# A change to a kernel

A Trainium2 kernel in raw Bass. Each change is traced through the code before it is run; then its result is given, and at the end why.

## The inputs

From the reference program:

~~~python
kernel_name = 'mk_vit_tower_d1_tok_img1024_r4_0c5a11'
~~~

The reference program's inputs, by name, type and shape:

~~~text
x: float32 [16, 3, 96, 96]
L0_tok_weight: float32 [256, 768]
L0_tok_class_token: float32 [1, 1, 256]
L0_tok_pos_embedding: float32 [1, 1, 256]
L0_attn_Wqkv: float32 [256, 768]
L0_attn_Wout: float32 [256, 256]
L0_attn_bout: float32 [256]
L0_ffn_w_q: float32 [256, 512]
L0_ffn_w_k: float32 [256, 512]
L0_ffn_w_gate: float32 [256, 64]
L0_ffn_value_experts: float32 [8, 8, 256, 64]
L0_ffn_output_experts: float32 [8, 8, 64, 256]
~~~

## The kernel

This version passes the check below. Parts that the changes do not touch are left out, as marked.

~~~python
from contextlib import ExitStack
import numpy as np
import concourse.bass as bass
from concourse import mybir
from concourse.alu_op_type import AluOpType as ALU
ACT = mybir.ActivationFunctionType
AX = mybir.AxisListType.X
F32 = mybir.dt.float32
F32R = mybir.dt.float32r
BF16 = mybir.dt.bfloat16
U8 = mybir.dt.uint8
P = 128
B, CH, IMG, PATCH = 16, 3, 96, 16
SIDE = IMG // PATCH
NPATCH = SIDE * SIDE
S = NPATCH + 1
D = 256
KC = D // P
DIN = PATCH * PATCH * CH
DC = DIN // P
T = B * S
GI = 3
G = -(-B // GI)
R = GI * S
RL = -(-R // 16) * 16
TP = G * R
NT = -(-T // P)
HALF = T // 2
NH1, DH1 = 16, 16
PAIRS = NH1 // 2
JP = 4
RT = 2
JS = JP // RT
BI = 4
NB = B // BI
# ... lines 36 to 41 stand in the diff
NMU = C2 * NE // MEU
NMR = 4
TI = [range(t * P // S, (min((t + 1) * P, T) - 1) // S + 1) for t in range(NT)]
TI_MAX = max(len(i) for i in TI)
TROWS = [min(P, T - t * P) for t in range(NT)]
ROUND = 12582912.0
Q_EPS = 1e-5
BIG = 3.0e38
# ... lines 50 to 55 left out
NCONST = _w
def shape_constants():
    c = np.zeros((P, NCONST), np.float32)
    def put(name, a):
        c[:a.shape[0], _C[name][0]:_C[name][0] + a.shape[1]] = a
    r = np.arange(P)
    put("ident", np.eye(P, dtype=np.float32))
    i = ((r % DH1) // 2).astype(np.float32)
    theta = np.power(np.float32(10000.0), np.float32(-2.0) * (i - np.float32(1.0)) / np.float32(DH1))
    ang = (np.arange(S, dtype=np.float32)[None, :] * theta[:, None].astype(np.float32)).astype(np.float32)
    put("cos", np.cos(ang))
    put("sin", np.sin(ang) * np.where(r % 2 == 0, -1.0, 1.0)[:, None].astype(np.float32))
# ... lines 68 to 77 stand in the diff
    rows = np.zeros((3, 2 * R), np.float32)
    rows[0, :R] = 1.0
    rows[1, :R] = np.arange(R) % S == 0
    rows[2, R:] = 1.0
    put("rowsel", rows)
    put("hsel", (np.arange(NH2 * NE)[:, None] // NE == np.arange(NH2)[None, :]).astype(np.float32))
    return c
def bcast(ap, axis, n):
    v = ap.unsqueeze(axis)
    shape = list(v.shape)
    shape[axis] = n
    return v.to_broadcast(shape)
def vit_block(nc, x, tokw, vecs, consts, wqkv, wout, w2, ve, oe, mask_rows, out):
    with ExitStack() as ctx:
        def sem(name):
            return ctx.enter_context(nc.semaphore(name))
        def sbuf(stack, name, shape, dt=F32, side="left"):
            return stack.enter_context(nc.sbuf_tensor(name, shape, dt, side=side))
        cst = sbuf(ctx, "cst", [P, NCONST])
# ... lines 97 to 113 left out
        xhat = sbuf(ctx, "xhat", [R, 2, D])
        first = ExitStack()
        proj = ExitStack()
        wqhi = sbuf(proj, "wqhi", [P, 5, KC, D], F32R, "right")
# ... lines 118 to 125 stand in the diff
        xp = sbuf(tok, "xp", [RL, G, DIN])
        sqjunk = sbuf(tok, "sqjunk", [R, 2, DIN])
        NQB = 3
        qb = sbuf(tok, "qb", [R, NQB, DIN], BF16)
        NQT = 4
        qT = sbuf(tok, "qT", [P, NQT, DC, R + 1], BF16)
        tw = sbuf(tok, "tw", [P, DC * D])
        tern = sbuf(tok, "tern", [P, DC * D], BF16)
        vrow = sbuf(tok, "vrow", [3, D])
        wqraw = sbuf(tok, "wqraw", [P, 5, KC, D])
# ... lines 136 to 141 left out
        iam = sbuf(tok, "iam", [R, G])
        qsc = sbuf(tok, "qsc", [R, G])
        dqs = sbuf(tok, "dqs", [R, G])
        tok.close()
# ... lines 146 to 160 stand in the diff
        first.close()
        last = ctx
        v2 = sbuf(last, "v2", [P, NT, NH2, DH2])
        x2hi = sbuf(ctx, "x2hi", [P, KC, TP], F32R)
        x2lo = sbuf(ctx, "x2lo", [P, KC, TP], F32R)
        h1T = sbuf(last, "h1T", [P, KC, TP])
        ez = sbuf(last, "ez", [P, NT, NH2 * NE])
        gate = sbuf(last, "gate", [P, NT, NH2, NE])
        gtop = sbuf(last, "gtop", [P, NT, NH2])
        geq = sbuf(last, "geq", [P, 2, NH2, NE])
        grk = sbuf(last, "grk", [P, 2, NH2])
        onehot = sbuf(last, "onehot", [P, NT, NH2, NE], U8)
        gm = sbuf(last, "gm", [P, NT, NH2, NE])
        gmThi = sbuf(last, "gmThi", [NH2 * NE, T], F32R)
# ... lines 175 to 190 stand in the diff
        def oe_units(name, n, dt):
            return [sbuf(last, f"{name}{u}", [P, OEU, D], dt) for u in n]
        late = range(NOE, NOR)
        oeraw, oehi, oelo = oe_units("oeraw", [1], F32), oe_units("oehi", late, F32R), oe_units("oelo", late, F32R)
        maskb = sbuf(last, "maskb", [P, NMR, MEU, T], BF16)
# ... lines 196 to 204 left out
        ps = ctx.enter_context(nc.psum_tensor("ps", [P, 8, 512], F32))
# ... lines 206 to 208 left out
        ve_in = [sem(f"ve_in{e}") for e in range(NVR)]
        oe_in = [sem(f"oe_in{e}") for e in range(NOR)]
        mask_out = sem("mask_out")
        mask_in = [sem(f"mask_in{w}") for w in range(NMR)]
# ... lines 213 to 222 stand in the diff
            a, b = _C[name]
            return cst[0:rows, a:b]
        def images(g):
            return min(GI, B - g * GI)
        def split3(pe, o, lhi, llo, rhi, rlo, start, stop):
# ... lines 228 to 240 stand in the diff
            return len([j for j in PJ[:n + 1] if j[0] == "v" or j[3] % 2 == 0])
        def rope_reads(n):
            return QSTEPS * len([j for j in PJ[:n - PJ[n][3] % 2] if j[0] == "qk" and j[3] % 2 == 0]) + 2
        QK2 = [(hf, c, kind) for hf in range(2) for c in range(C2) for kind in "kq"]
# ... lines 245 to 276 left out
        def _(sp):
# ... lines 278 to 280 left out
            sp.dma_start(cst[:, 0:P], consts[:, 0:P]).then_inc(ident_in, 16)
# ... lines 282 to 285 left out
            sp.dma_start(cst[:, P:], consts[:, P:]).then_inc(const_in, 16)
# ... lines 287 to 289 left out
            sp.dma_start(wqraw[:], wqkv).then_inc(wqkv_in, 16)
# ... lines 291 to 294 left out
            def ve_load(e):
                sp.wait_ge(sm["vehi_ready"], e - NVR + 1)
                sp.wait_ge(sm["velo_ready"], e - NVR + 1)
# ... lines 298 to 304 left out
            def mask_load(w):
                if w >= NMR:
                    sp.wait_ge(sm["glo_ready"], MEU * (w - NMR + 1))
                c, e = w * MEU // NE, w * MEU % NE
                for p_ in range(2):
                    r0 = (2 * c + p_) * NE + e
                    sp.dma_start(maskb[p_ * DH2:(p_ + 1) * DH2, w % NMR],
                                 bcast(mask_rows[r0:r0 + MEU], 0, DH2)).then_inc(mask_in[w % NMR], 16)
# ... lines 313 to 322 left out
            sp.wait_ge(sm["s2_ps"], G)
# ... lines 324 to 335 left out
                    sp.wait_ge(sm["out_ready"], 2 * m + hf + 1)
                    sp.dma_start(out[m, :, hf], yo[:, m, hf]).then_inc(out_done, 16)
            sp.wait_ge(out_done, 16 * 2 * KC)
        @block.gpsimd
# ... lines 340 to 345 stand in the diff
                pool.tensor_tensor(wqlo[:, b], wqraw[:, b], wqhi[:, b].bitcast(F32),
                                   ALU.subtract).then_inc(sm["wqlo_ready"], 1)
            for g in range(G):
                pool.wait_ge(sm["sq_done"], g + 1)
                s_ = slice(g, g + 1)
                pool.tensor_scalar(msq[:, s_], ssq[:, s_], 1.0 / DIN, 1e-6, ALU.mult, ALU.add).then_inc(sm["msq_ready"], 1)
# ... lines 352 to 354 left out
            pool.tensor_copy(gate_sel[:], bcast(cols("hsel", NH2 * NE), 2, DH2)).then_inc(sm["pool_setup"], 1)
            def w2_lo(n):
                pool.wait_ge(sm["w2hi_ready"], n + 1)
                part = slice(n % 2 * W2C // 2, (n % 2 + 1) * W2C // 2)
                pool.tensor_tensor(w2lo[:, n // 2, part], w2raw[:, n // 2, part], w2hi[:, n // 2, part].bitcast(F32),
                                   ALU.subtract).then_inc(sm["w2lo_ready"], 1)
# ... lines 361 to 365 left out
            rstd_of(0, 1)
            for g in range(G - 1):
                pool.wait_ge(sm["xhat_ready"], g + 1 if g + 2 < G else G)
# ... lines 369 to 374 stand in the diff
            for n in range(4):
                pool.wait_ge(sm["den_ps"], max(n - 1, 0) + 1)
                w2_lo(n)
            def ve_lo(e):
                if e >= NVR:
                    pool.wait_ge(sm["ve_ps"], NT * (e - NVR + 1))
                pool.wait_ge(sm["vehi_ready"], e + 1)
                pool.tensor_tensor(velo[:, e % NVR], veraw[:, e % NVR], vehi[:, e % NVR].bitcast(F32),
                                   ALU.subtract).then_inc(sm["velo_ready"], 1)
            for g in range(GI):
                rstd_of(1, g)
            pool.wait_ge(sm["x2lo_ready"], GI)
# ... lines 387 to 391 left out
            def less_max(g):
                k, n = g % 2, C2 * images(g)
                pool.wait_ge(sm["sc_ready"], g + 1)
                pool.tensor_tensor(sc[:, k, 0:n], sc[:, k, 0:n], bcast(mx2[:, k, 0:n], 2, S),
                                   ALU.subtract).then_inc(sm["sub_ready"], 1)
            def probabilities(g):
                k, ni = g % 2, images(g)
                n = C2 * ni
                pool.wait_ge(sm["rs_ready"], g + 1)
                pool.tensor_tensor(prob[:, :, g * R:g * R + ni * S].rearrange("p c (i s) -> p c i s", s=S),
                                   pe2[:, k, 0:n].rearrange("p (c i) s -> p c i s", c=C2),
                                   bcast(rs2[:, k, 0:n].rearrange("p (c i) -> p c i", c=C2), 3, S),
                                   ALU.mult).then_inc(sm["p2_ready"], 1)
# ... lines 405 to 408 left out
            for n in range(NJ):
# ... lines 410 to 417 left out
                if n >= LAST:
                    e, t, h0, h1 = JOBS[n]
                    m, hs = TROWS[t], slice(h0, h1)
                    pool.wait_ge(sm["sel_ready"], n - NT + 1)
                    pool.tensor_tensor(v2[0:m, t, hs], v2[0:m, t, hs], bcast(gtop[0:m, t, hs], 2, DH2),
                                       ALU.mult).then_inc(sm["v2_ready"], 1)
        @block.scalar
        def _(act):
# ... lines 426 to 431 left out
            def round_up(g):
                act.wait_ge(sm["qpar"], g + 1)
                act.activation(xp[0:R, g], xp[0:R, g], ACT.Copy, bias=ROUND,
                               scale=qsc[:, g:g + 1]).then_inc(sm["yround_ready"], 1)
            def quantised_T(g):
# ... lines 437 to 439 left out
                src = ps[:, g % 2, :].bitcast(BF16)[:, 0:DC * (R + 1)].rearrange("p (c t) -> p c t", c=DC)
                act.activation(qT[:, g % NQT, :, 0:R], src[:, :, 0:R], ACT.Copy).then_inc(sm["qT2_sb"], 1)
            def x1_hi(g):
                act.wait_ge(sm["x1T_ps"], g + 1)
                act.activation(x1hi[:, :, g * R:(g + 1) * R],
                               ps[:, 4 + g % 2, 0:KC * R].rearrange("p (c t) -> p c t", c=KC),
                               ACT.Copy).then_inc(sm["x1hi_ready"], 1)
            def wq_hi(b):
                act.wait_ge(wqkv_in, 16)
                act.activation(wqhi[:, b], wqraw[:, b], ACT.Copy).then_inc(sm["wqhi_ready"], 1)
            def w2_hi(n):
                part = slice(n % 2 * W2C // 2, (n % 2 + 1) * W2C // 2)
                act.wait_ge(w2_in, 16)
                act.activation(w2hi[:, n // 2, part], w2raw[:, n // 2, part], ACT.Copy).then_inc(sm["w2hi_ready"], 1)
            def proj_read(n):
                what, a, c, kind = PJ[n]
                if what == "qk" and kind % 2:
                    return
                act.wait_ge(sm["proj1_ps"], n + 1)
                if what == "qk":
# ... lines 460 to 478 stand in the diff
                act.activation(biasb[:], ps[0:R, 7, :].rearrange("p (a d) -> p a d", a=2),
                               ACT.Copy).then_inc(sm["bias_sb"], 1)
            square(0)
# ... lines 482 to 490 left out
            act.activation(tern[:], tw[:], ACT.Copy, bias=-ROUND).then_inc(sm["tern_ready"], 1)
# ... lines 492 to 505 left out
            wq_hi(3)
            x1_hi(1)
            wq_hi(4)
# ... lines 509 to 520 stand in the diff
                if kind == 1 and b >= 1:
# ... lines 522 to 528 stand in the diff
                        src = src.rearrange("p r (c x) -> p r c x", c=KC)
                        dst = ed[:, :, :, 2 * t:2 * t + 2].rearrange("p r c i j s -> p r c (i j s)")
                    act.activation(dst, src, ACT.Exp, scale=DH1 ** -0.5).then_inc(sm["exp_ready"], 1)
# ... lines 532 to 540 stand in the diff
                    act.wait_ge(sm["ve_ps"], NT * (e - NVR + 1))
                act.activation(vehi[:, e % NVR], veraw[:, e % NVR], ACT.Copy).then_inc(sm["vehi_ready"], 1)
            for b in range(NB):
                exps(b, 0)
# ... lines 545 to 547 left out
            def x2_hi(g):
                act.wait_ge(sm["x2T_ps"], g + 1)
                src = ps[:, 2 + g % 2, 0:2 * KC * R].rearrange("p (a c t) -> p a c t", a=2, c=KC)
                act.activation(h1T[:, :, g * R:(g + 1) * R], src[:, 1], ACT.Copy)
                act.activation(x2hi[:, :, g * R:(g + 1) * R], src[:, 0], ACT.Copy).then_inc(sm["x2hi_ready"], 1)
            def exp_gate(t):
                act.wait_ge(sm["gate_ps"], t + 1)
                act.activation(ez[0:TROWS[t], t], ps[0:TROWS[t], t % 2, 0:NH2 * NE], ACT.Exp,
                               scale=-1.0).then_inc(sm["ez_ready"], 1)
            def qk2_evac(n):
                hf, c, kind = QK2[n]
                act.wait_ge(sm["qk2_ps"], n + 1)
                src, col = ps[:, 4 + n % 4, 0:HALF], slice(hf * HALF, (hf + 1) * HALF)
# ... lines 561 to 570 stand in the diff
                elif kind == "gate":
                    exp_gate(n)
                elif kind == "qk":
                    qk2_evac(n)
            def first_expert(g):
                act.wait_ge(sm["ve_ps"], g + 1)
                act.activation(v2[0:TROWS[g], g].rearrange("p a b -> p (a b)"), ps[0:TROWS[g], 4 + g % 4, :],
                               ACT.Copy).then_inc(sm["sel0_ready"], 1)
            def exp2(g):
                act.wait_ge(sm["sub_ready"], g + 1)
                if g >= 2:
                    act.wait_ge(sm["p2_ready"], g - 1)
                n = C2 * images(g)
                act.activation(pe2[:, g % 2, 0:n], sc[:, g % 2, 0:n], ACT.Exp).then_inc(sm["e2_ready"], 1)
            def gmT_evac(g):
                act.wait_ge(sm["gmT_ps"], g + 1)
                act.activation(gmThi[:, g * P:g * P + TROWS[g]], ps[0:NH2 * NE, g % 2, 0:TROWS[g]],
                               ACT.Copy).then_inc(sm["gmThi_ready"], 1)
# ... lines 589 to 595 stand in the diff
                ins.then_inc(sm["ptb_ready"], 1)
            def oe_hi(u):
                act.wait_ge(oe_in[u % NOR], 16 * (u // NOR + 1))
                if u >= NOR:
                    act.wait_ge(sm["main_ps"], OEU * (u - NOR + 1))
                act.activation(oehi[u % NOR][:], oeraw[RAW[u]][:], ACT.Copy).then_inc(sm["oehi_ready"], 1)
# ... lines 602 to 605 left out
            for n in range(2 * C2):
                c, hf = n // 2, n % 2
                act.wait_ge(sm["gateb_ps"], n + 1)
                act.activation(gateb[:, c, hf * HALF:(hf + 1) * HALF], ps[:, hf, 0:HALF],
                               ACT.Copy).then_inc(sm["gateb_ready"], 1)
# ... lines 611 to 619 left out
            def oT_hi(c):
                act.wait_ge(sm["ot_ready"], c)
                if c >= 2:
                    act.wait_ge(sm["glo_ready"], (c - 1) * NE)
                act.activation(oT[:, c % 2, 0], ot[:], ACT.Copy).then_inc(sm["oThi_ready"], 1)
# ... lines 625 to 629 left out
        def _(dve):
            count = {}
            def step(name, ins):
                count[name] = count.get(name, 0) + 1
                ins.then_inc(sm[name], 1)
                dve.wait_ge(sm[name], count[name])
# ... lines 636 to 639 left out
            def quant_scales(groups):
                def each(op):
                    for g in groups:
                        op(slice(g, g + 1)).then_inc(sm["qchain"], 1)
# ... lines 644 to 649 left out
                for g in groups:
                    s_ = slice(g, g + 1)
                    dve.scalar_tensor_tensor(out=qsc[:, s_], in0=rrms[:, s_], scalar=127.0, in1=iam[:, s_],
                                             op0=ALU.mult, op1=ALU.mult).then_inc(sm["qpar"], 1)
# ... lines 654 to 693 left out
            dve.tensor_reduce(small[:, 0:1], tw[:], AX, ALU.add, apply_absolute_value=True).then_inc(sm["wabs"], 1)
# ... lines 695 to 699 left out
            dve.tensor_scalar(tw[:], tw[:], -1.0, ROUND, ALU.max, ALU.add).then_inc(sm["tern_pre"], 1)
# ... lines 701 to 709 left out
            dve.tensor_scalar(dqs[:], amc[:], small[0:R, 3:4], None, ALU.mult).then_inc(sm["dqs_ready"], 1)
# ... lines 711 to 731 left out
            def rope(hf, c, kinds=(0, 2)):
                im = slice(hf * B // 2, (hf + 1) * B // 2)
                def by_image(a):
                    return a.rearrange("p (i s) -> p i s", s=S)
                def many(ins):
                    ins.then_inc(sm["rope_t"], 1)
                    count["rope_t"] = count.get("rope_t", 0) + 1
                cos, sin = bcast(cols("cos"), 1, B // 2), bcast(cols("sin"), 1, B // 2)
                for kind in kinds:
                    n, w = PJ.index(("qk", hf, c, kind)), kind // 2
                    own, other = (by_image(ps[:, PJB[m], 0:HALF]) for m in (n, n + 1))
                    tmp, part = by_image(ropet[:, w]), by_image(ropex[:, w])
                    dve.wait_ge(sm["proj1_ps"], n + 2)
                    many(dve.tensor_tensor(part, other, sin, ALU.mult))
# ... lines 746 to 759 stand in the diff
            rope(1, 0)
            rope(1, 1, (0,))
            causal(0)
            rope(1, 1, (2,))
            dve.wait_ge(sm["proj1_ps"], NPJ)
            dve.memset(yT[:, :, T:TP], 0.0).then_inc(sm["yT_pad"], 1)
            def denominators(b):
# ... lines 767 to 769 left out
                dve.reciprocal(rden[:], ps[:, 5 + 2 * (b % 2), 0:UN * S]).then_inc(sm["rden_ready"], 1)
            def normalise(b):
                dve.wait_ge(sm["rden_ready"], b + 1)
                dve.wait_ge(sm["pv_ps"], b + 1)
                dve.tensor_tensor(yT[:, :, b * BI * S:(b + 1) * BI * S],
                                  ps[:, 4 + 2 * (b % 2), 0:UN * S].rearrange("p (c t) -> p c t", c=KC),
                                  rden[:].rearrange("p (c t) -> p c t", c=KC), ALU.mult).then_inc(sm["yT_ready"], 1)
# ... lines 777 to 814 left out
            def gates(tiles):
                m, n, w = TROWS[tiles[0]], len(tiles), slice(tiles[0], tiles[-1] + 1)
                dve.wait_ge(sm["ez_ready"], tiles[-1] + 1)
                def heads(a):
                    return a.rearrange("p t h e -> p (t h) e")
                z, gt, eq, hot = ez[0:m, w], heads(gate[0:m, w]), heads(geq[0:m, 0:n]), heads(onehot[0:m, w])
                top, first = gtop[0:m, w].rearrange("p t h -> p (t h)"), grk[0:m, 0:n].rearrange("p t h -> p (t h)")
# ... lines 822 to 825 left out
                step("gchain", dve.tensor_tensor(eq, eq, bcast(cols("rank", m), 1, n * NH2), ALU.mult))
                step("gchain", dve.tensor_reduce(first, eq, AX, ALU.max))
                step("gchain", dve.tensor_tensor(hot, eq, bcast(first, 2, NE), ALU.is_equal))
                dve.tensor_tensor(heads(gm[0:m, w]), hot, gt, ALU.mult).then_inc(sm["gm_ready"], 1)
            def row_max(g):
                k, n = g % 2, C2 * images(g)
# ... lines 832 to 839 stand in the diff
                dve.wait_ge(sm["e2_ready"], g + 1)
                if g >= 2:
                    dve.wait_ge(sm["p2_ready"], g - 1)
                step("schain", dve.tensor_reduce(sm2[:, k, 0:n], pe2[:, k, 0:n], AX, ALU.add))
                dve.reciprocal(rs2[:, k, 0:n], sm2[:, k, 0:n]).then_inc(sm["rs_ready"], 1)
# ... lines 845 to 851 left out
            def select(n):
                e, t, h0, h1 = JOBS[n]
                dve.wait_ge(sm["ve_ps"], n + 1)
                if e == 1:
                    dve.wait_ge(sm["sel0_ready"], t + 1)
                else:
                    dve.wait_ge(sm["sel_ready"], n - 2 * NT + 1)
                m = TROWS[t]
                dve.copy_predicated(v2[0:m, t, h0:h1], bcast(onehot[0:m, t, h0:h1, e], 2, DH2),
                                    ps[0:m, JBANK[n], 0:(h1 - h0) * DH2].rearrange("p (a b) -> p a b", b=DH2)).then_inc(
                    sm["sel_ready"], 1)
            def first_chunk(hf):
                col = slice(hf * HALF, (hf + 1) * HALF)
                dve.wait_ge(sm["pv0_ps"], hf + 1)
                if hf == 0:
                    dve.wait_ge(sm["gateb_ready"], 2 * C2)
                step("oT_hi", dve.tensor_tensor(ot[:, col], ps[:, 2 + hf, 0:HALF], gateb[:, 0, col], ALU.mult))
                step("oT_hi", dve.tensor_copy(oT[:, 0, 0, col], ot[:, col]))
                dve.wait_ge(mask_in[0], 32)
                dve.tensor_tensor(gx[:, 0, 0, hf], maskb[:, 0, 0, col], oT[:, 0, 0, col].bitcast(F32),
                                  ALU.mult).then_inc(sm["g_ready"], 1)
# ... lines 873 to 878 stand in the diff
                gate_halves(t)
            for n in range(NT, NJ):
                select(n)
                if n >= LAST + NT and n < LAST + NT + 2:
# ... lines 883 to 895 left out
            for k in range(1, C2 * NE):
                c, w = k // NE, k // MEU
                if k % NE == PV_AT + 3 and c + 1 < C2:
                    o = PVB[c + 1]
                    dve.wait_ge(sm["pv2_ps"], c + 1)
                    dve.tensor_tensor(by_half(ot[:]), ps[:, o:o + 2, 0:HALF], by_half(gateb[:, c + 1]),
                                      ALU.mult).then_inc(sm["ot_ready"], 1)
# ... lines 903 to 914 left out
                dve.tensor_tensor(gx[:, k % NGR].rearrange("p a b t -> p a (b t)"),
                                  bcast(maskb[:, w % NMR, k % MEU], 1, 2), oT[:, c % 2].bitcast(F32),
                                  ALU.mult).then_inc(sm["glo_ready"], 1)
            for m in range(KC):
                for hf in range(2):
                    dve.wait_ge(sm["acc_done"], 2 * m + hf + 1)
                    dve.tensor_tensor(yo[:, m, hf], ps[:, 2 * m + hf, 0:HALF], h1T[:, m, hf * HALF:(hf + 1) * HALF],
                                      ALU.add).then_inc(sm["out_ready"], 1)
        @block.tensor
        def _(pe):
# ... lines 925 to 935 left out
            def qT_there(g):
                pe.wait_ge(sm["qT2_sb"], g + 1)
            def turn_q(g):
# ... lines 939 to 943 left out
                dst = ps[:, g % 2, :].bitcast(BF16)
# ... lines 945 to 958 left out
            def turn_x(g):
                pe.wait_ge(sm["xhat_ready"], g + 1)
                if g >= 2:
                    pe.wait_ge(sm["x1lo_ready"], g - 1)
# ... lines 963 to 966 left out
            WB = (0, 2, 1, 3)
            def bank_free(m):
                if PJ[m][0] == "v" or PJ[m][3] % 2 == 0:
                    pe.wait_ge(sm["act_read"], act_reads(m))
                if PJ[m][0] == "qk":
                    pe.wait_ge(sm["rope_t"], rope_reads(m))
            def proj_job(n):
                what, a, c, kind = PJ[n]
                pe.wait_ge(sm["x1lo_ready"], GI if n < NEARLY else G)
                pe.wait_ge(sm["wqlo_ready"], WB[kind] + 1 if what == "qk" else 5)
# ... lines 977 to 980 left out
                elif PJB[n] >= 4:
                    pe.wait_ge(sm["x1lo_ready"], G)
# ... lines 983 to 986 left out
                if what == "qk":
                    for k in range(KC):
                        wb, tc, col = WB[kind], slice(a * HALF, (a + 1) * HALF), slice(c * P, (c + 1) * P)
# ... lines 990 to 1000 stand in the diff
                if what == "turn":
                    turn_q(n)
                elif what == "total":
# ... lines 1004 to 1010 left out
                else:
                    proj_job(n)
            for n in range(NSTART, NPJ):
# ... lines 1014 to 1019 stand in the diff
                    for n in range(NPJ):
                        if PJB[n] < 4 and n not in PJPREV:
                            bank_free(n)
                for t in range(2):
                    if b + kind:
                        pe.wait_ge(sm["exp_ready"], 4 * b + 2 * kind + t - 1)
                    for ii in range(2):
                        i = b * BI + 2 * t + ii
                        for c in range(KC):
# ... lines 1029 to 1037 stand in the diff
                    pe.wait_ge(sm["act_read"], act_reads(NPJ - 1))
                    pe.wait_ge(sm["rope_t"], rope_reads(NPJ - 1))
                if b >= 2:
                    pe.wait_ge(sm["yT_ready"], b - 1)
                for ii in range(BI):
                    if ii % 2 == 0:
                        pe.wait_ge(sm["en_ready"], 2 * b + ii // 2 + 1)
# ... lines 1045 to 1053 left out
            def denominators(b):
                pe.wait_ge(sm["exp_ready"], 4 * b + 4)
                if b < 2:
                    pe.wait_ge(sm["act_read"], act_reads(NPJ - 1))
                    pe.wait_ge(sm["rope_t"], rope_reads(NPJ - 1))
# ... lines 1059 to 1065 stand in the diff
                if g < NOP:
                    pe.wait_ge(wout_in, 16)
                    pe.wait_ge(sm["yT_ready"], NB - 1)
                else:
# ... lines 1070 to 1076 left out
            def turn_x2(g):
# ... lines 1078 to 1082 left out
                for a in range(2):
                    for c in range(KC):
                        src = (h[:, g] if a else xhat[:, g % 2])[:, c * P:(c + 1) * P]
# ... lines 1086 to 1112 left out
            def qk2_job(n):
                hf, c, kind = QK2[n]
# ... lines 1115 to 1120 left out
                else:
                    pe.wait_ge(sm["qk2_ready"], n - 3)
# ... lines 1123 to 1129 left out
            pe.wait_ge(sm["w2lo_ready"], 4)
# ... lines 1131 to 1140 left out
            def value_job(n):
                e, t, h0, h1 = JOBS[n]
                before = JPREV[n]
                if before < 0:
                    pe.wait_ge(sm["qk2_ready"], 4 * C2 - 4 + n + 1)
                elif before < NT:
                    pe.wait_ge(sm["sel0_ready"], before + 1)
                else:
                    pe.wait_ge(sm["sel_ready"], before - NT + 1)
                if t == 0:
                    pe.wait_ge(sm["velo_ready"], e + 1)
# ... lines 1152 to 1155 left out
                ins.then_inc(sm["ve_ps"], 1)
            def turn_gates(t):
# ... lines 1158 to 1163 left out
                pe.transpose(ps[0:NH2 * NE, t % 2, 0:m], gm[0:m, t].rearrange("p a b -> p (a b)"),
                             cst[0:m, 0:m]).then_inc(sm["gmT_ps"], 1)
            def gate_rows(n):
# ... lines 1167 to 1172 left out
                rows, col = gate_sel[:, 2 * c:2 * c + 2].rearrange("p a b -> p (a b)"), slice(hf * HALF, (hf + 1) * HALF)
                pe.matmul(ps[:, hf, 0:HALF], rows, gmTlo[:, col], start=True, stop=False)
                pe.matmul(ps[:, hf, 0:HALF], rows, gmThi[:, col], start=False, stop=True).then_inc(sm["gateb_ps"], 1)
            def scores2(g):
# ... lines 1177 to 1192 stand in the diff
                if t < 2:
                    pe.wait_ge(sm["gateb_ready"], 2 * C2)
                else:
# ... lines 1196 to 1203 stand in the diff
                for i in TI[t]:
                    kind = (i // (B // 2), t > 0 and i in TI[t - 1], t + 1 < NT and i in TI[t + 1])
                    if runs and runs[-1][0] == kind:
                        runs[-1][1].append(i)
                    else:
                        runs.append((kind, [i]))
# ... lines 1210 to 1217 left out
            def pair_attention(c):
                o = PVB[c]
                if c < 3:
                    pe.wait_ge(sm["sel_ready"], max(m for m in range(NJ) if JBANK[m] in (o, o + 1)) - NT + 1)
                else:
                    pe.wait_ge(sm["ot_ready"], c - 2)
# ... lines 1224 to 1226 left out
                ins.then_inc(sm["pv2_ps"], 1)
            def product(k, m, hf):
                u = k // OEU
                col = slice(m * P, (m + 1) * P)
                return split3(pe, ps[:, 2 * m + hf, 0:HALF], oehi[u % NOR][:, k % OEU, col], oelo[u % NOR][:, k % OEU, col],
                              gx[:, k % NGR, 0, hf], gx[:, k % NGR, 1, hf], k == 0, k == C2 * NE - 1)
            def first_product(hf):
                def operands(m):
                    return ps[:, 2 * m + hf, 0:HALF], slice(m * P, (m + 1) * P)
                if hf == 0:
                    pe.wait_ge(sm["oelo_ready"], 1)
                    pe.wait_ge(sm["ptb_ready"], NT)
                pe.wait_ge(sm["g_ready"], hf + 1)
                for m in range(KC):
                    o, col = operands(m)
                    pe.matmul(o, oelo[0][:, 0, col], gx[:, 0, 0, hf], start=True, stop=False)
                    pe.matmul(o, oehi[0][:, 0, col], gx[:, 0, 0, hf], start=False, stop=False)
                pe.wait_ge(sm["glo_ready" if hf else "g0_ready"], 1)
                for m in range(KC):
                    o, col = operands(m)
# ... lines 1247 to 1249 left out
            for n in range(NJ):
# ... lines 1251 to 1260 left out
                if n in (LAST + NT, LAST + NT + 1):
                    hf = n - LAST - NT
                    for t in range(half_tile + 1) if hf == 0 else range(half_tile + 1, NT):
                        pe.wait_ge(sm["v2_ready"], t + 1)
                        pe.wait_ge(sm["ptb_ready"], t + 1)
                        if t == 0:
                            pe.wait_ge(sm["sc_ready"], G)
                        ins = attend2(0, t, 2)
                    ins.then_inc(sm["pv0_ps"], 1)
# ... lines 1270 to 1273 left out
            for k in range(1, C2 * NE):
                pe.wait_ge(sm["oelo_ready"], k // OEU + 1)
                pe.wait_ge(sm["glo_ready"], k + 1)
# ... lines 1277 to 1285 left out
def kernel(**inputs):
# ... lines 1287 to 1290 left out
    rows = np.zeros((G * GI, S, DIN), np.float32)
    rows[:B, 1:] = patches
    rows = np.concatenate([rows.reshape(G, R, DIN), np.zeros((G, RL - R, DIN), np.float32)], 1)
    tokw = np.asarray(inputs["L0_tok_weight"]).T.reshape(DC, P, D).transpose(1, 0, 2).reshape(P, DC * D)
    vecs = np.concatenate([np.asarray(inputs["L0_tok_pos_embedding"]).reshape(1, D),
                           np.asarray(inputs["L0_tok_class_token"]).reshape(1, D),
                           np.asarray(inputs["L0_attn_bout"]).reshape(1, D)])
# ... lines 1298 to 1304 stand in the diff
    ve = np.asarray(inputs["L0_ffn_value_experts"]).transpose(0, 2, 1, 3)
    ve = ve.reshape(NE, KC, P, NH2 * DH2).transpose(0, 2, 1, 3)
    oe = np.asarray(inputs["L0_ffn_output_experts"]).reshape(NE, C2, 2 * DH2, D).transpose(1, 0, 2, 3)
    oe = oe.reshape(C2, NE // OEU, OEU, P, D).transpose(0, 1, 3, 2, 4).reshape(NOU, P, OEU, D)
    arrays = {"x_rows": rows, "tok_weight": tokw, "vectors": vecs, "constants": shape_constants(),
              "w_qkv": wqkv, "w_out": wout, "w_qkgate": w2, "value_w": ve, "output_w": oe}
# ... lines 1311 to 1319 left out
~~~

## The check

Each version is built for the chip and then run in the instruction-level simulator with its race detector on. The run must end, and the outputs must be finite and agree with the reference within bounds. A version can fail by a data race, a semaphore race, a deadlock, NaN or inf, wrong values, a read of memory that it has not written, or a refusal by the build. The simulator fills memory that was never written with NaN and refuses most reads of bytes that still belong to an earlier tile. The race detector takes semaphore waits and drains, with what follows from them, as order. Queue order serves between TensorE's matmuls and transposes, except in the row-tile case below; on another engine it does not order a compute instruction's write after an earlier compute instruction's read, whatever the distance. It also counts as data races, when nothing orders them, two engines on one PSUM bank and 32-partition quadrant, reads included; two matmuls from different row tiles of one tiling mode into one bank and quadrant; and two Pool instructions in which different Q7 cores both read or both write the same 16 partitions, the cores being counted from each operand's start partition. A wait on an engine's compute instruction covers its earlier compute instructions. Most reads of SBUF or PSUM bytes last written under another tensor's name are refused, padding included.

## Change 1, to the kernel above

~~~diff
--- before.py
+++ after.py
@@ -36,6 +36,7 @@
 UN = KC * BI
 NH2, DH2, NE = 8, 64, 8
 C2 = NH2 // 2
+QR = DH2 + S
 OEU = 4
 NOU = C2 * NE // OEU
 MEU = 2
@@ -68,10 +69,11 @@
     scale2 = DH2 ** -0.5
     put("par", np.stack([(r // DH1) % 2 == 0, (r // DH1) % 2 == 1, (r < DH2) * scale2, (r >= DH2) * scale2]
                     + [r // 32 % JS == j for j in range(JS)], 1))
-    r2, k2 = np.arange(2 * S), np.arange(S)
-    put("keep", ((r2 % S)[:, None] <= k2[None, :]).astype(np.float32))
-    put("cbias", np.where(k2[None, :] > (r2 % S)[:, None], -BIG, 0.0).astype(np.float32))
-    put("blk2", ((r2 // S)[:, None] == np.arange(32)[None, :] // DH1).astype(np.float32))
+    k2 = np.arange(S)
+    key = r % DH2
+    put("keep", ((key < S)[:, None] & (key[:, None] <= k2[None, :])).astype(np.float32))
+    put("cbias", np.where((k2[None, :] > (r % DH2)[:, None]) & (r % DH2 < S)[:, None], -BIG, 0.0).astype(np.float32))
+    put("blk2", ((key < S)[:, None] & ((r // DH2)[:, None] == np.arange(32)[None, :] // DH1)).astype(np.float32))
     put("blk", np.concatenate([(t * P + r)[:, None] // S == t * P // S + np.arange(TI_MAX)[None, :]
                                for t in range(NT)], 1).astype(np.float32))
     put("rank", np.tile(np.arange(NE, 0, -1, dtype=np.float32), (P, 1)))
@@ -118,8 +120,8 @@
         wqlo = sbuf(proj, "wqlo", [P, 5, KC, D], F32R, "right")
         x1hi = sbuf(proj, "x1hi", [P, KC, TP], F32R, "right")
         x1lo = sbuf(proj, "x1lo", [P, KC, TP], F32R, "right")
-        x1hi2 = sbuf(proj, "x1hi2", [P, KC, B, 2, S], F32R, "right")
-        x1lo2 = sbuf(proj, "x1lo2", [P, KC, B, 2, S], F32R, "right")
+        x1hi2 = sbuf(proj, "x1hi2", [P, KC, B, DH2], F32R, "right")
+        x1lo2 = sbuf(proj, "x1lo2", [P, KC, B, DH2], F32R, "right")
         wo = sbuf(first, "wo", [P, KC, D])
         biasb = sbuf(first, "biasb", [R, 2, D])
         tok = ExitStack()
@@ -146,15 +148,15 @@
         ropet = sbuf(first, "ropet", [P, 2, HALF])
         ropex = sbuf(first, "ropex", [P, 2, HALF])
         qun = sbuf(first, "qun", [P, KC, B, JS, S])
-        kun = sbuf(first, "kun", [P, KC, B, 2, S])
+        kun = sbuf(first, "kun", [P, KC, B, QR])
         qrot = sbuf(first, "qrot", [P, KC, B, JS, S])
-        krot = sbuf(first, "krot", [P, KC, B, 2, S])
-        vblk = sbuf(first, "vblk", [2 * S, B, PAIRS, 2, DH1])
+        krot = sbuf(first, "krot", [P, KC, B, QR])
+        vblk = sbuf(first, "vblk", [QR, B, PAIRS, 2, DH1])
         w2raw = sbuf(first, "w2raw", [P, KC, W2C])
         proj.close()
         soft = ExitStack()
-        en = sbuf(soft, "en", [2 * S, 2, 2, RT, KC, 2, JS, S], F32, "right")
-        ed = sbuf(soft, "ed", [2 * S, RT, KC, BI, JS, S], F32, "right")
+        en = sbuf(soft, "en", [QR, 2, 2, RT, KC, 2, JS, S], F32, "right")
+        ed = sbuf(soft, "ed", [QR, RT, KC, BI, JS, S], F32, "right")
         rden = sbuf(soft, "rden", [P, UN * S], F32, "right")
         yT = sbuf(soft, "yT", [P, KC, TP], F32, "right")
         soft.close()
@@ -175,16 +177,16 @@
         gmTlo = sbuf(last, "gmTlo", [NH2 * NE, T], F32R)
         maskT = sbuf(last, "maskT", [NH2 * NE, T], BF16)
         gateb = sbuf(last, "gateb", [P, C2, T])
-        sc = sbuf(last, "sc", [2 * S, 2, C2 * GI, S])
-        pe2 = sbuf(last, "pe2", [2 * S, 2, C2 * GI, S])
-        mx2 = sbuf(last, "mx2", [2 * S, 2, C2 * GI])
-        sm2 = sbuf(last, "sm2", [2 * S, 2, C2 * GI])
-        rs2 = sbuf(last, "rs2", [2 * S, 2, C2 * GI])
-        prob = sbuf(last, "prob", [2 * S, C2, T])
+        sc = sbuf(last, "sc", [QR, 2, C2 * GI, S])
+        pe2 = sbuf(last, "pe2", [QR, 2, C2 * GI, S])
+        mx2 = sbuf(last, "mx2", [QR, 2, C2 * GI])
+        sm2 = sbuf(last, "sm2", [QR, 2, C2 * GI])
+        rs2 = sbuf(last, "rs2", [QR, 2, C2 * GI])
+        prob = sbuf(last, "prob", [QR, C2, T])
         ptb = sbuf(last, "ptb", [P, NT, NH2, TI_MAX, S])
         yo = sbuf(last, "yo", [P, KC, 2, HALF])
         qk = ExitStack()
-        q2 = sbuf(qk, "q2", [P, C2, B, 2, S])
+        q2 = sbuf(qk, "q2", [P, C2, T])
         k2 = sbuf(qk, "k2", [P, C2, T])
         qk.close()
         NOR, NOE = 4, 2
@@ -213,10 +215,10 @@
         out_done = sem("out_done")
         names = """pool_setup ident_ready bias_ps bias_sb wabs tot_ps wscale clip_t tern_pre tern_ready sq_done msq_ready rrms_ready
             qpar dqs_ready amaxed yround_ready qb_ready qT_ps proj_ps h0_ready lnv_ready rstd_ready xhat_ready x1T_ps x1hi_ready
-            x1lo_ready x1_twice wqhi_ready wqlo_ready w2hi_ready w2lo_ready act_read rope_t proj1_ps qT2_sb
+            x1lo_ready x1_apart apart_zero keys_zero vblk_zero wqhi_ready wqlo_ready w2hi_ready w2lo_ready act_read rope_t proj1_ps qT2_sb
             s_ps exp_ready en_ready pv_ps den_ps rden_ready yT_ready yT_pad op_ps h0b_ready h1_ready x2T_ps x2hi_ready
             x2lo_ready qk2_ps qk2_ready gate_ps ez_ready gchain gm_ready gmT_ps gmThi_ready gmTlo_ready maskT_ready gateb_ps gateb_ready
-            s2_ps sc_ready sub_ready e2_ready schain rs_ready p2_ready pt_ps pv0_ps g0_ready pv2_ps ot_ready glo_ready ptb_ready vehi_ready velo_ready ve_ps sel0_ready sel_ready
+            s2_ps sc_ready sub_ready e2_ready schain sc_zero rs_ready p2_ready pt_ps pv0_ps g0_ready pv2_ps ot_ready glo_ready ptb_ready vehi_ready velo_ready ve_ps sel0_ready sel_ready
             v2_ready oT_hi oThi_ready oTlo_ready g_ready main_ps oehi_ready oelo_ready acc_done out_ready qchain lnchain""".split()
         sm = {n: sem(n) for n in names}
         def cols(name, rows=P):
@@ -228,13 +230,14 @@
             pe.matmul(o, llo, rhi, start=start, stop=False)
             pe.matmul(o, lhi, rlo, start=False, stop=False)
             return pe.matmul(o, lhi, rhi, start=False, stop=stop)
-        NV = B // 2
+        NVI = 4
+        NV = B // NVI
         def qk_set(hf, c):
             return [("qk", hf, c, kind) for kind in range(4)]
         PJ = qk_set(0, 0) + qk_set(0, 1) + [("v", m, 0, 0) for m in range(NV // 2)] + qk_set(1, 0)
         PJ += [("v", m, 0, 0) for m in range(NV // 2, NV)] + qk_set(1, 1)
         NPJ, NEARLY = len(PJ), KC * 4
-        PJB = [6, 7, 0, 1] + [2, 3, 4, 5] + [6, 7, 0, 1] + [2, 3, 4, 5] + [6, 7, 0, 1] + [6, 7, 4, 5]
+        PJB = [6, 7, 0, 1] + [2, 3, 4, 5] + [6, 7] + [0, 1, 2, 3] + [4, 5] + [6, 7, 4, 5]
         PJPREV = [max([m for m in range(n) if PJB[m] == PJB[n]], default=-1) for n in range(NPJ)]
         QSTEPS = 5
         def act_reads(n):
@@ -340,6 +343,8 @@
         def _(pool):
             pool.memset(ones[:], 1.0).then_inc(sm["pool_setup"], 1)
             pool.memset(half_neg[:], -0.5).then_inc(sm["pool_setup"], 1)
+            for apart in (x1hi2, x1lo2):
+                pool.memset(apart[:, :, :, S:].bitcast(F32), 0.0).then_inc(sm["apart_zero"], 1)
             pool.wait_ge(sm["pool_setup"], 2)
             def qkv_lo(b):
                 pool.wait_ge(sm["wqhi_ready"], b + 1)
@@ -369,6 +374,10 @@
                 qkv_lo(g)
                 if g + 2 < G:
                     rstd_of(0, g + 2)
+            pool.wait_ge(sm["wqlo_ready"], 5)
+            pool.memset(vblk[:].rearrange("p i h a b -> p (i h a b)"), 0.0).then_inc(sm["vblk_zero"], 1)
+            for keys in (kun, krot):
+                pool.memset(keys[:, :, :, S:DH2], 0.0).then_inc(sm["keys_zero"], 1)
             pool.wait_ge(sm["x1lo_ready"], G)
             for g in range(G):
                 pool.tensor_tensor(h[:, g], h[:, g], biasb[:, 1], ALU.add).then_inc(sm["h0b_ready"], 1)
@@ -460,19 +469,18 @@
                     if n == 0:
                         act.wait_ge(sm["qb_ready"], G)
                     im = slice(a * B // 2, (a + 1) * B // 2)
-                    dst, par = (kun, 0) if kind else (qun, 4)
                     src = ps[:, PJB[n], 0:HALF].rearrange("p (i s) -> p i s", s=S)
                     for j in range(2):
-                        ins = act.activation(dst[:, c, im, j], src, ACT.Copy,
-                                             scale=cols("par")[:, par + j:par + j + 1])
+                        dst = kun[:, c, im, DH2 * j:DH2 * j + S] if kind else qun[:, c, im, j]
+                        ins = act.activation(dst, src, ACT.Copy, scale=cols("par")[:, (0 if kind else 4) + j:][:, 0:1])
                 else:
                     if a == 0:
-                        act.wait_ge(sm["wqlo_ready"], 5)
-                    src = ps[0:2 * S, PJB[n], :].rearrange("p (h a b) -> p h a b", a=2, b=DH1)
-                    dst = vblk[:, 2 * a:2 * a + 2].rearrange("p i h a b -> p (i h) a b")
-                    for p_ in range(2):
-                        ins = act.activation(dst[:, :, p_], src[:, :, p_], ACT.Copy,
-                                             scale=cols("blk2", 2 * S)[:, DH1 * p_:DH1 * p_ + 1])
+                        act.wait_ge(sm["vblk_zero"], 1)
+                    for ii in range(2):
+                        src = ps[DH2 * ii:DH2 * ii + S, PJB[n], :].rearrange("p (i a x) -> p i a x", a=2, x=P)
+                        for p_ in range(2):
+                            dst = vblk[DH2 * p_:DH2 * p_ + S, NVI * a + ii:NVI * (a + 1):2, :, p_]
+                            ins = act.activation(dst, src[:, :, p_].rearrange("p i (h d) -> p i h d", d=DH1), ACT.Copy)
                 ins.then_inc(sm["act_read"], 1)
             def bias_rows():
                 act.wait_ge(sm["bias_ps"], 1)
@@ -509,12 +517,11 @@
             for g in range(2, G):
                 x1_hi(g)
                 w2_hi(g - 2)
-            def x1_pairs(hf):
+            def x1_apart(hf):
                 tc, im = slice(hf * HALF, (hf + 1) * HALF), slice(hf * B // 2, (hf + 1) * B // 2)
-                for once, twice in ((x1hi, x1hi2), (x1lo, x1lo2)):
+                for once, apart in ((x1hi, x1hi2), (x1lo, x1lo2)):
                     src = once[:, :, tc].bitcast(F32).rearrange("p c (i s) -> p c i s", s=S)
-                    for p_ in range(2):
-                        act.activation(twice[:, :, im, p_], src, ACT.Copy).then_inc(sm["x1_twice"], 1)
+                    act.activation(apart[:, :, im, 0:S], src, ACT.Copy).then_inc(sm["x1_apart"], 1)
             def exps(b, kind):
                 if kind == 0 and b >= 2:
                     act.wait_ge(sm["pv_ps"], b - 1)
@@ -522,7 +529,7 @@
                     act.wait_ge(sm["den_ps"], b)
                 for t in range(2):
                     act.wait_ge(sm["s_ps"], 4 * b + 2 * kind + t + 1)
-                    src = ps[0:2 * S, 2 * t:2 * t + 2, 0:KC * 2 * JS * S]
+                    src = ps[0:QR, 2 * t:2 * t + 2, 0:KC * 2 * JS * S]
                     if kind == 0:
                         dst = en[:, b % 2, t].rearrange("p r c i j s -> p r (c i j s)")
                     else:
@@ -532,9 +539,9 @@
             for n in range(NPJ):
                 proj_read(n)
                 if n == 2:
-                    x1_pairs(0)
+                    x1_apart(0)
                 elif n == 6:
-                    x1_pairs(1)
+                    x1_apart(1)
             def ve_hi(e):
                 act.wait_ge(ve_in[e % NVR], 16 * (e // NVR + 1))
                 if e >= NVR:
@@ -561,10 +568,7 @@
                 if kind == "k":
                     act.activation(k2[:, c, col], src, ACT.Copy).then_inc(sm["qk2_ready"], 1)
                 else:
-                    for p_ in range(2):
-                        ins = act.activation(q2[:, c, 8 * hf:8 * hf + 8, p_], src.rearrange("p (i s) -> p i s", s=S),
-                                             ACT.Copy, scale=cols("par")[:, 2 + p_:3 + p_])
-                    ins.then_inc(sm["qk2_ready"], 1)
+                    act.activation(q2[:, c, col], src, ACT.Copy, scale=DH2 ** -0.5).then_inc(sm["qk2_ready"], 1)
             for kind, n in D_ORDER:
                 if kind == "turn":
                     x2_hi(n)
@@ -589,7 +593,7 @@
             def spread_p(t):
                 m = TROWS[t]
                 act.wait_ge(sm["pt_ps"], t + 1)
-                src = ps[0:m, t % 2, 0:NH2 * S].rearrange("p (h s) -> p h s", h=NH2)
+                src = ps[0:m, t % 2, :].rearrange("p (h s) -> p h s", h=NH2)[:, :, 0:S]
                 for j in range(len(TI[t])):
                     ins = act.activation(ptb[0:m, t, :, j], src, ACT.Copy,
                                          scale=cols("blk", m)[:, t * TI_MAX + j:t * TI_MAX + j + 1])
@@ -746,14 +750,14 @@
                     dve.wait_ge(sm["act_read"], act_reads(n))
                     step("rope_t", dve.tensor_tensor(tmp, own, cos, ALU.mult))
                     step("rope_t", dve.tensor_tensor(tmp, tmp, part, ALU.add))
-                    dst, par = (krot, 0) if kind else (qrot, 4)
                     for j in range(2):
-                        many(dve.tensor_scalar(dst[:, c, im, j], tmp, cols("par")[:, par + j:par + j + 1], None, ALU.mult))
+                        dst = krot[:, c, im, DH2 * j:DH2 * j + S] if kind else qrot[:, c, im, j]
+                        many(dve.tensor_scalar(dst, tmp, cols("par")[:, (0 if kind else 4) + j:][:, 0:1], None, ALU.mult))
             def causal(b):
                 for t in range(2):
                     dve.wait_ge(sm["exp_ready"], 4 * b + t + 1)
                     v = en[:, b % 2, t].rearrange("p r c i j s -> p (r c i j) s")
-                    dve.tensor_tensor(v, v, bcast(cols("keep", 2 * S), 1, 2 * KC * JP),
+                    dve.tensor_tensor(v, v, bcast(cols("keep", QR), 1, 2 * KC * JP),
                                       ALU.mult).then_inc(sm["en_ready"], 1)
             rope(0, 0)
             rope(0, 1)
@@ -832,8 +836,10 @@
                 dve.wait_ge(sm["s2_ps"], g + 1)
                 if g >= 2:
                     dve.wait_ge(sm["e2_ready"], g - 1)
-                src = ps[0:2 * S, 2 + g % 2, 0:n * S].rearrange("p (u s) -> p u s", s=S)
-                step("schain", dve.tensor_tensor(sc[:, k, 0:n], src, bcast(cols("cbias", 2 * S), 1, n), ALU.add))
+                for p_ in range(2):
+                    rows = slice(DH2 * p_, DH2 * p_ + S)
+                    src = ps[rows, 2 + p_, 0:n * S].rearrange("p (u s) -> p u s", s=S)
+                    step("schain", dve.tensor_tensor(sc[rows, k, 0:n], src, bcast(cols("cbias")[rows], 1, n), ALU.add))
                 dve.tensor_reduce(mx2[:, k, 0:n], sc[:, k, 0:n], AX, ALU.max).then_inc(sm["sc_ready"], 1)
             def row_sum(g):
                 k, n = g % 2, C2 * images(g)
@@ -873,6 +879,7 @@
                 step("oT_hi", dve.tensor_tensor(oT[:, 0, 1, col], ot[:, col], oT[:, 0, 0, col].bitcast(F32), ALU.subtract))
                 dve.tensor_tensor(gx[:, 0, 1, hf], maskb[:, 0, 0, col], oT[:, 0, 1, col].bitcast(F32),
                                   ALU.mult).then_inc(sm["glo_ready" if hf else "g0_ready"], 1)
+            step("sc_zero", dve.memset(sc[:].rearrange("p a u s -> p (a u s)"), 0.0))
             for tiles in GATES:
                 gates(tiles)
             for t in range(NT):
@@ -990,11 +997,13 @@
                         ins = split3(pe, ps[:, PJB[n], 0:HALF], wqhi[:, wb, k, col], wqlo[:, wb, k, col],
                                      x1hi[:, k, tc], x1lo[:, k, tc], k == 0, k == KC - 1)
                 else:
-                    pe.wait_ge(sm["x1_twice"], 4 * (2 * a * 2 // B + 1))
-                    for ii in range(2):
+                    pe.wait_ge(sm["apart_zero"], 2)
+                    pe.wait_ge(sm["x1_apart"], 2 * (a * NVI * 2 // B + 1))
+                    for ii in range(NVI // 2):
+                        i = NVI * a + 2 * ii
                         for k in range(KC):
-                            xh, xl = (x[:, k, 2 * a + ii].rearrange("p a s -> p (a s)") for x in (x1hi2, x1lo2))
-                            ins = split3(pe, ps[0:2 * S, PJB[n], ii * D:(ii + 1) * D], xh, xl,
+                            xh, xl = (x[:, k, i:i + 2].rearrange("p i s -> p (i s)")[:, 0:QR] for x in (x1hi2, x1lo2))
+                            ins = split3(pe, ps[0:QR, PJB[n], ii * D:(ii + 1) * D], xh, xl,
                                          wqhi[:, 4, k], wqlo[:, 4, k], k == 0, k == KC - 1)
                 ins.then_inc(sm["proj1_ps"], 1)
             for what, n in START:
@@ -1014,6 +1023,7 @@
                 proj_job(n)
             def scores(b, kind):
                 late = b * BI * 2 // B + 1
+                pe.wait_ge(sm["keys_zero"], 2)
                 pe.wait_ge(sm["rope_t"], 2 * QSTEPS * KC * late)
                 pe.wait_ge(sm["act_read"], act_reads(PJ.index(("qk", late - 1, KC - 1, 2))))
                 if b == kind == 0:
@@ -1029,9 +1039,9 @@
                             o = (c * 2 + ii) * JS * S
                             for r in range(RT):
                                 rows = slice(r * P // RT, (r + 1) * P // RT)
-                                key = (kun if kind else krot)[rows, c, i].rearrange("p a b -> p (a b)")
+                                key = (kun if kind else krot)[rows, c, i]
                                 qry = (qun if kind else qrot)[rows, c, i].rearrange("p a b -> p (a b)")
-                                ins = pe.matmul(ps[0:2 * S, 2 * t + r, o:o + JS * S], key, qry, start=True, stop=True)
+                                ins = pe.matmul(ps[0:QR, 2 * t + r, o:o + JS * S], key, qry, start=True, stop=True)
                     ins.then_inc(sm["s_ps"], 1)
             def attend(b):
                 if b < 2:
@@ -1059,7 +1069,7 @@
                 if b >= 2:
                     pe.wait_ge(sm["yT_ready"], b - 1)
                 for j in range(JP):
-                    ins = pe.matmul(ps[32 * j:32 * j + 32, 5 + 2 * (b % 2), 0:UN * S], cols("blk2", 2 * S),
+                    ins = pe.matmul(ps[32 * j:32 * j + 32, 5 + 2 * (b % 2), 0:UN * S], cols("blk2", QR),
                                     ed[:, j // JS, :, :, j % JS], start=True, stop=True)
                 ins.then_inc(sm["den_ps"], 1)
             def out_proj(g):
@@ -1177,16 +1187,18 @@
                 if g < 2:
                     pe.wait_ge(sm["x2lo_ready"], G)
                     pe.wait_ge(sm["qk2_ready"], 4 * C2)
-                else:
-                    pe.wait_ge(sm["sc_ready"], g - 1)
+                if g:
+                    pe.wait_ge(sm["sc_ready"], g)
                 ni = images(g)
                 for c in range(C2):
                     for ii in range(ni):
                         i = g * GI + ii
                         tc = slice(i * S, (i + 1) * S)
                         u = c * ni + ii
-                        ins = pe.matmul(ps[0:2 * S, 2 + g % 2, u * S:(u + 1) * S], q2[:, c, i].rearrange("p a b -> p (a b)"), k2[:, c, tc],
-                                        start=True, stop=True)
+                        for p_ in range(2):
+                            rows = slice(DH2 * p_, DH2 * (p_ + 1))
+                            ins = pe.matmul(ps[DH2 * p_:DH2 * p_ + S, 2 + p_, u * S:(u + 1) * S], q2[rows, c, tc], k2[rows, c, tc],
+                                            start=True, stop=True)
                 ins.then_inc(sm["s2_ps"], 1)
             def turn_p(t):
                 pe.wait_ge(sm["p2_ready"], TILE_G[t] + 1)
@@ -1196,8 +1208,8 @@
                     pe.wait_ge(sm["ptb_ready"], t - 1)
                 m = TROWS[t]
                 for c in range(C2):
-                    ins = pe.transpose(ps[0:m, t % 2, c * 2 * S:(c + 1) * 2 * S], prob[:, c, t * P:t * P + m],
-                                       cst[0:2 * S, 0:2 * S])
+                    ins = pe.transpose(ps[0:m, t % 2, c * P:c * P + QR], prob[:, c, t * P:t * P + m],
+                                       cst[0:QR, 0:QR])
                 ins.then_inc(sm["pt_ps"], 1)
             def attend2(c, t, o):
                 m, runs = TROWS[t], []
@@ -1298,7 +1310,8 @@
     w = np.asarray(inputs["L0_attn_Wqkv"])
     wq, wk, wv = w[:, :D], w[:, D:2 * D], w[:, 2 * D:]
     swap = np.arange(D) ^ 1
-    wqkv = np.stack([wq, wk, wq[:, swap], wk[:, swap], wv], 1).reshape(KC, P, 5, D).transpose(1, 2, 0, 3)
+    heads = wv.reshape(D, NH1 // 2, 2, DH1).transpose(0, 2, 1, 3).reshape(D, D)
+    wqkv = np.stack([wq, wk, wq[:, swap], wk[:, swap], heads], 1).reshape(KC, P, 5, D).transpose(1, 2, 0, 3)
     wout = np.asarray(inputs["L0_attn_Wout"]).reshape(KC, P, D).transpose(1, 0, 2)
     w2 = np.concatenate([np.asarray(inputs["L0_ffn_w_q"]), np.asarray(inputs["L0_ffn_w_k"]),
                          np.asarray(inputs["L0_ffn_w_gate"])], 1).reshape(KC, P, -1).transpose(1, 0, 2)
~~~

### Trace

1. Hunks in order.
- `QR = 64 + 37 = 101`; `keep`, `cbias`, `blk2` rebuilt on `r % 64`.
- `x1hi2`/`x1lo2` become `[P,2,16,64]`; `kun`/`krot` `[P,2,16,101]`; `vblk`, `en`, `ed`, `sc`, `pe2`, `mx2`, `sm2`, `rs2`, `prob` get 101 partitions; `q2` becomes `[P,4,592]`.
- New semaphores `x1_apart`, `apart_zero`, `keys_zero`, `vblk_zero`, `sc_zero`.
- `NVI = 4`, `NV = 4`, new `PJB` of 20 entries.
- Pool: memsets of the `x1hi2`/`x1lo2` gaps, of `vblk`, of the key gaps.
- Scalar: `proj_read`, `x1_apart`, `exps`, `qk2_evac`, `spread_p`.
- Vector: `rope`, `causal`, `row_max` on banks 2 and 3, the `sc` memset.
- Tensor: v jobs, `scores`, `denominators`, `scores2` as two row tiles, `turn_p`.
- Host: `wv` columns reordered as (parity, pair, d).

2. Space. `kun` and `krot` grow from 2·16·74·4 = 9472 to 12928 bytes per partition each. `x1hi2`, `x1lo2` shrink from 9472 to 8192, `q2` from 18944 to 9472. More partitions cost no bytes per partition. The first phase gains about 4.4 KiB; the total cannot be formed, as allocations are left out.

3. Does the `apart_zero` memset collide with anything? `pool.memset(apart[:, :, :, S:].bitcast(F32), 0.0)` is an early Pool instruction on the right side, where `proj` is the first printed tenant. It writes columns 37..63; `x1_apart` writes 0..36. The v job waits `apart_zero` 2 and `x1_apart` 2·(a·8//16+1) = 2, 2, 4, 4 for a = 0..3, and each half increments twice. Two memsets on the same partitions with start 0 use the same Q7 cores.

4. Is a float32 write into a float32r matmul operand legal? `x1hi2` is declared `F32R` and feeds `split3` as the stationary operand. Its gap is now written through `.bitcast(F32)`. Every printed write of an `F32R` tensor in the passing code uses the `F32R` view, and `.bitcast(F32)` appears there only on reads. The Trainium skill, "DMA: Bandwidth & Descriptors", treats a float32r destination as a cast, so the types are distinct. Whether the build demands that a float32r operand be produced as float32r, the Trainium skill does not say. The value is zero, exact in both types. This stays open as a possible refusal that the printed lines cannot confirm.

5. Who held the bytes of `vblk`, `kun`, `krot` before the Pool memsets? They are allocated after `tok.close()`, so they reuse `tok` bytes. Offsets past `biasb`: `xp` 0–18432, `sqjunk` to 24576, `qb` to 29184, `qT` (4·6·112·2 = 5376) to 34560, `tw` to 40704, `tern` to 43776, `vrow` to 44800, `wqraw` to 55040, then the small scale tiles. New layout: `ropet`, `ropex` to 4736, `qun` to 14208, `kun` to 27136, `qrot` to 36608, `krot` to 49536, `vblk` (16384) to 65920, `w2raw` after. Alignment padding is not counted.

6. So `kun` lies over `xp`, `sqjunk`, `qb`; `krot` over `tw`, `tern`, `vrow`, `wqraw`; `vblk` over `wqraw` and the small tiles. Which waits precede the memsets? `pool.wait_ge(sm["xhat_ready"], g + 1 if g + 2 < G else G)` gives 6 at g = 4, so all six token groups are normalised. That follows the token matmuls, which read `qT` and `tern`, the transposes of `qb`, and the uses of `dqs`; the links are in lines left out. `pool.wait_ge(sm["wqlo_ready"], 5)` is a wait on Pool's own `qkv_lo(4)`, covering its earlier reads of `wqraw` and `ssq`, and through `wqhi_ready` the Scalar reads. `vrow` is read for `bias_ps`; `biasb` feeds the same chain, in lines left out. No unordered earlier reader is visible.

7. The removed wait `wqlo_ready` 5 in `proj_read` is replaced by `vblk_zero` 1, which follows it. Key gap columns 37..63 are disjoint from the Scalar and Vector writes at 0..36 and 64..100; `scores` waits `keys_zero` 2. `w2raw` moves up by 6912 bytes, further from the `tok` bytes.

8. Banks of the jobs. n = 0..7 use 6,7,0,1,2,3,4,5; v jobs 8, 9 use 6, 7; n = 10..13 use 0..3; v jobs 14, 15 use 4, 5; n = 16..19 use 6,7,4,5. `PJPREV[16..19]` = 8, 9, 14, 15, all v jobs, released by `act_read`. `PJPREV[14]` = 6: `rope_reads(6)` = 5·3+2 = 17, reached once `own * cos` of the fourth rope unit ends. Banks 0..3 are last used by n = 10..13 and freed before `scores(0, 0)`. Vector reads `other` from bank n+1, which Scalar skips, and reads `own` after `act_read`.

9. V values. Job a, `ii`: images 4a+2ii and 4a+2ii+1 land on PSUM rows 0..36 and 64..100, columns `ii*256`. The second `start=True` clears bits only after the first group ended. Scalar's `ii` picks the row half; `vblk[.., 4a+ii : 4a+4 : 2]` gives images 4a+ii and 4a+ii+2, matching source index `i`. `a=2, x=128` picks parity, matching the host `heads`. The copies shift partitions 0→64 and 64→0, with 37 partitions from legal starts; all reads are of written rows.

10. Scores. Gap keys are zero, so rows 37..63 hold score 0, exp 1. `keep` zeroes them in `en`; `blk2` and `vblk` are zero there for `ed` and `attend`. All 101 rows are written before being read.

11. `scores2`. Parity 0 contracts rows 0..63 into bank 2, partitions 0..36; parity 1 contracts rows 64..127 into bank 3, partitions 64..100. Different row tiles reach different banks, as the Trainium skill, "PSUM — Partial Sum Buffer", requires. Columns reach 12·37 = 444. Both banks are now used every g, and `sc_ready` ≥ g orders g after `row_max(g-1)`. At g = 0, `x2lo_ready` ≥ 6 frees both banks from the x2 transposes. `attend2(0, t, 2)` waits `sc_ready` 6. Can the tighter wait deadlock? `row_max(g-1)` needs `s2_ps` g and `e2_ready` g−2 only; the interleaving with `select` is in lines left out.

12. The `sc` memset. `sc` is allocated after `first.close()`, on the left, so it reuses `first` bytes. Offsets past `xhat`: `v2` 10240, `x2hi`, `x2lo`, `h1T` 5328 each (26224), gate tiles about 4800 (31000), `gmThi`, `gmTlo`, `maskT` 5920 (36950), `gateb` 9472 (46400), `sc` to about 49950. In `first`, `wo` and `biasb` take 4096, `krot` spans 40704–53632. So `sc` lies over `krot`, read last by `scores(3, 0)` on TensorE. The memset stands after the Vector `normalise` and second layer-norm calls, whose waits `pv_ps` ≥ 4 and later TensorE counts cover those matmuls. `step` orders the memset before `row_max`.

13. Gap rows of the second softmax. `sc` rows 37..63 are 0, max 0, difference 0, exp 1, sum 37, all finite and written under each name. `cbias[rows]` starts at the same partition as `sc[rows]`. `turn_p` writes columns c·128..c·128+100; `spread_p` reads head 2c at c·128 and head 2c+1 at c·128+64, 37 columns each, inside the written range.

14. Forecast. No step found a certain fault. The riskiest new accesses are the Pool memsets over `tok` bytes, closed by `wqlo_ready` 5 after `xhat_ready` 6, and the `.bitcast(F32)` write into `F32R` operands, which could meet a refusal that the printed lines do not establish. A pass is expected, with a refusal as the next likeliest outcome.

Verdict before the run: it passes the check (chance of passing: 57 in 100).

### Result

The version passed the check.

## Why change 1 passed

A near version failed with a data race:

~~~text
RaceCondition: Single-core race (core 0)
WRITE(vblk) without proper synchronization with prior op READ(wqraw) which is Pool instruction #31, but this WRITE is only synchronized with Pool instructions through #30.
Prior Instruction I-219 :  PL TensorTensor wait:S[wqhi_ready]>=5 out=[dt.float32r@wqlo_set+2048:[[2560, 128], [1, 512]]] in=[dt.float32@wqraw_set+2048:[[2560, 128], [1, 512]], dt.float32@wqhi_set+2048:[[2560, 128], [1, 512]]] op=AluOpType.subtract  update:S[wqlo_ready]++1
Current Instruction I-222 :  PL Memset out=[dt.float32@vblk_set:[[4096, 101], [1, 4096]]] mode=Const constant=0  update:S[vblk_zero]++1
~~~

From that version to this one:

~~~diff
--- before.py
+++ after.py
@@ -344,4 +344,6 @@
             pool.memset(ones[:], 1.0).then_inc(sm["pool_setup"], 1)
             pool.memset(half_neg[:], -0.5).then_inc(sm["pool_setup"], 1)
+            for apart in (x1hi2, x1lo2):
+                pool.memset(apart[:, :, :, S:].bitcast(F32), 0.0).then_inc(sm["apart_zero"], 1)
             pool.wait_ge(sm["pool_setup"], 2)
             def qkv_lo(b):
@@ -373,6 +375,5 @@
                 if g + 2 < G:
                     rstd_of(0, g + 2)
-            for apart in (x1hi2, x1lo2):
-                pool.memset(apart[:, :, :, S:].bitcast(F32), 0.0).then_inc(sm["apart_zero"], 1)
+            pool.wait_ge(sm["wqlo_ready"], 5)
             pool.memset(vblk[:].rearrange("p i h a b -> p (i h a b)"), 0.0).then_inc(sm["vblk_zero"], 1)
             for keys in (kun, krot):
~~~

The version could most easily have broken at the new Pool memset of `vblk`. `vblk` is allocated after `tok.close()`, so it reuses token-phase bytes, among them part of `wqraw`. The last printed Pool read of `wqraw` is `qkv_lo(4)`, the subtraction that writes `wqlo[:, 4]`.

The deciding rule comes from the check's description: outside TensorE, queue order does not order a compute instruction's write after an earlier compute instruction's read, whatever the distance. The Trainium skill, "GPSIMD Engine Reference", also states that consecutive Pool instructions are not a barrier between Q7 cores.

The line that keeps it right is `pool.wait_ge(sm["wqlo_ready"], 5)`, placed directly before `pool.memset(vblk[:]...)`. Each `qkv_lo` increments `wqlo_ready` once on completion, so 5 is the end of block 4.

The near version lacks that wait. Its message names the pair: I-219 waits `wqhi_ready>=5` and reads `wqraw_set+2048`, which is block 4 (4·2·256 = 2048), and I-222 is the memset of `vblk`. The write was ordered only through Pool instruction #30, while the read was #31. The two `apart_zero` memsets stood just before the `vblk` memset there and ordered nothing.

In the kernel before the change, ScalarE made the first write of `vblk` behind `act.wait_ge(sm["wqlo_ready"], 5)`. A run on a chip: not run.

The trace in hindsight. Step 6 decided it: it placed `vblk` over `wqraw` and closed the overlap with `pool.wait_ge(sm["wqlo_ready"], 5)`, the pair that the near version's message names.

One figure is false and decided nothing: in step 2 the first phase gains 2·3456 − 2·1280 = 4352 bytes, which is 4.25 KiB and not about 4.4 KiB.

Steps 5 and 12 summed offsets without padding and without the allocations left out. Step 6 rested on left-out lines for the chain behind `xhat_ready` and for `vrow`. Step 11 rested on them for freedom from deadlock, and step 12 for the place of the `sc` memset after `normalise`.

The result settles step 2 (the space fits), step 4 (the build accepts the `.bitcast(F32)` memset into an `F32R` tensor) and the deadlock doubt of step 11, for the build and the simulator only.

To carry over. When a change adds or moves the first write of a raw Bass buffer that reuses a freed tensor's bytes, find the last reader of the old tensor and check for a semaphore wait on it, even when reader and writer are both Pool instructions. The order that a wait removed from the old first writer gave has to hold before the new one too, by a wait or an explicit drain.
